# A change to a kernel

A Trainium2 kernel in raw Bass. Each change is traced through the code before it is run; then its result is given, and at the end why.

## The inputs

From the reference program:

~~~python
kernel_name = 'mk_conv_seq_d4_conv_nhwc768_r2_fec910'
~~~

The reference program's inputs, by name, type and shape:

~~~text
x: float32 [2, 64, 64, 384]
L0_conv_w1: float32 [2, 8, 48, 48]
L0_conv_b1: float32 [2, 8, 48]
L0_conv_w2: float32 [2, 8, 48, 48]
L0_conv_b2: float32 [2, 8, 48]
L1_conv_w1: float32 [2, 8, 48, 48]
L1_conv_b1: float32 [2, 8, 48]
L1_conv_w2: float32 [2, 8, 48, 48]
L1_conv_b2: float32 [2, 8, 48]
L2_conv_w1: float32 [8, 48, 48, 2]
L2_conv_b1: float32 [8, 48, 2]
L2_conv_w2: float32 [8, 48, 48, 2]
L2_conv_b2: float32 [8, 48, 2]
L3_conv_w1: float32 [2, 8, 48, 48]
L3_conv_b1: float32 [2, 8, 48]
L3_conv_w2: float32 [2, 8, 48, 48]
L3_conv_b2: float32 [2, 8, 48]
~~~

## The kernel

This version passes the check below. Parts that the changes do not touch are left out, as marked.

~~~python
import numpy as np
B, H, W, C = 2, 64, 64, 384
NB = 8
BS = C // NB
P = 128
NT = C // P
HP = H // 2
KW = W // 2 + 1
Q = 64
TOK = H * W
MODES = KW * H
BANK = 512
# ... lines 13 to 19 left out
PASS_GROUPS = len(GROUPS)
# ... lines 21 to 25 left out
STEPS = 2 * PASS_STEPS
ALL_STEPS = B * STEPS
ALL_GROUPS = PASSES * PASS_GROUPS
STEP_COLS = 2 * H * max(GROUPS)
ITEMS = 2 * PASS_GROUPS
# ... lines 31 to 37 left out
Y_SLOTS = 3
# ... lines 39 to 45 left out
A_ROUNDS, C_ROUNDS = ALL_STEPS + 6, ALL_STEPS + L3_LAG + 3
# ... lines 47 to 69 left out
def order():
    o = [("S1", 0, v) for v in range(S1_UNITS)]
    for r in range(A_ROUNDS):
        if r < ALL_STEPS:
            o += [("S2", r)]
        if 0 <= r - 4 < ALL_STEPS:
# ... lines 76 to 82 left out
        if 0 <= r - 1 < ALL_STEPS:
# ... lines 84 to 86 left out
        if 0 <= r - 2 < ALL_STEPS:
# ... lines 88 to 96 left out
        if 0 <= r - ALL_STEPS - 4 < 2:
            o += [("CF", 0, r - ALL_STEPS - 4)]
# ... lines 99 to 102 left out
    for z in range(1, ITEMS + 2):
        if z < ITEMS:
            o += [("H1", z, 0), ("H1", z, 1)]
        if z < ITEMS:
            if 2 <= z + 1 < ITEMS:
# ... lines 108 to 111 left out
        if z < ITEMS:
            o += [("H1", z, 2), ("H1", z, 3)]
            if 2 <= z + 1 < ITEMS:
# ... lines 115 to 117 left out
        if z < ITEMS:
            o += [("H2", z, 1)]
    for r in range(C_ROUNDS):
        if r < ALL_STEPS:
# ... lines 122 to 124 left out
        if 0 <= r - L3_LAG < ALL_STEPS:
            o += [("3L3", r - L3_LAG)]
        if r < ALL_STEPS:
# ... lines 128 to 131 left out
        if 0 <= r - L3_LAG < ALL_STEPS:
            o += [("4L3", r - L3_LAG)]
        if 0 <= r - L3_LAG - 1 < ALL_STEPS:
# ... lines 135 to 144 left out
        self.vec, self.act, v, a = {}, {}, 0, 0
# ... lines 146 to 219 left out
def build(nc, x, consts, fwd_c_dram, inv_c_dram, conv_w3, conv_w4, conv_bias, l1_w3, l1_bias, l1_q, l1_e, l1_t,
# ... lines 221 to 229 left out
    with ctx:
        def sb(name, n):
            return ctx.enter_context(nc.sbuf_tensor(name, [P, n], F32))
        def sem(name):
            return ctx.enter_context(nc.semaphore(name))
# ... lines 235 to 314 left out
        def y(m, side):
            n = 2 * 2 * H * GROUPS[m // 2]
            at = m % Y_SLOTS * 4 * STEP_COLS + side * n
            return RX[0:FOLD_ROWS + 1, at:at + n].rearrange("p (t k a h) -> p t k a h", t=2, a=2, h=H)
        def plane(m, side, a):
            return y(m, side)[:, :, :, a]
        def in_region(region, at, sizes):
            views = []
            for n in sizes:
                views.append(region[:, at:at + n])
                at += n
            return views
        fwd_c = RF[0:FOLD_ROWS + 1, :]
        uv0, uv1, v3, v4, inv_c = in_region(RG, 0, [4 * N, 4 * N, V3, V4, INV])
        assert 8 * N + V3 + V4 + INV <= G_COLS
        an1, s_sum0, s_sum1 = in_region(RG, G_COLS, [PAIRS * N] * 3)
        assert 3 * PAIRS * N <= G_COLS
        an0, kf0, c0, c1 = in_region(RX, b_at, [PAIRS * N, PAIRS * N, N, N])
        assert Y_SLOTS * 4 * STEP_COLS <= BM_AT and b_at + 2 * PAIRS * N + 2 * N <= BM_AT + BM_SLOTS * BM_COLS
        kf1, r0, r1 = in_region(RD, 0, [PAIRS * N] * 3)
        assert 3 * PAIRS * N <= (D_SLOTS + TURN_SLOTS) * TURN_COLS
        raw0, s0, s1 = in_region(RA, 0, [PAIRS * N] * 3)
        assert 3 * PAIRS * N <= A_SLOTS * STEP_COLS
        rc0, rc1 = in_region(RN, W3 + W4 + NB, [N, N])
        assert W3 + W4 + NB + 2 * N <= AN_SLOTS * MODES
        fwd_c_view = fwd_c.rearrange("p (t f m r) -> p t f m r", t=2, f=2, r=P)
        inv_c_view = inv_c.rearrange("p (m f c) -> p m f c", m=2, f=2)
        v3_view = v3.rearrange("p (s g r) -> p s g r", s=2, r=ROWS)
        v4_view = v4.rearrange("p (b r) -> p b r", r=HALF)
        def by_pair(a):
            return a.rearrange("p (g n) -> p g n", n=N)
        uv = [a.rearrange("p (f t n) -> p f t n", f=2, t=2) for a in (uv0, uv1)]
        cos_part = [c0, c1]
        cos_sum = [rc0, rc1]
        kf = [by_pair(a) for a in (kf0, kf1)]
        result = [a.rearrange("p (t s n) -> p t s n", t=2, s=2) for a in (r0, r1)]
        an = [by_pair(a) for a in (an0, an1)]
        raw = by_pair(raw0)
        s_of = [a.rearrange("p (f g n) -> p f g n", f=2, g=2) for a in (s0, s1)]
        s_sum = [a.rearrange("p (f g n) -> p f g n", f=2, g=2) for a in (s_sum0, s_sum1)]
        prep, prep_at, at = {}, {}, 0
        for name, n in (("va0", NB // 2 * BS), ("va1", NB // 2 * BS), ("vn0", NB // 2 * BS), ("vn1", NB // 2 * BS),
                        ("vas", NB // 2 * BS), ("vad", NB // 2 * BS), ("vns", NB // 2 * BS), ("vnd", NB // 2 * BS),
                        ("v", V3), ("q0", NB * ROWS), ("q1", NB * ROWS), ("q", NB * ROWS),
                        ("e0", NB * BS), ("e1", NB * BS), ("d", NB * BS), ("e", NB * BS),
                        ("t0", NB * BS), ("t1", NB * BS), ("w4", V4)):
            prep[name] = RG[:, at:at + n]
            prep_at[name] = at
            at += n
        assert at <= 2 * G_COLS
        psum = ctx.enter_context(nc.psum_tensor("psum", [P, UNITS * UNIT], F32))
        def unit(key):
            at = plan.unit[key] % UNITS * UNIT
            return psum[:, at:at + UNIT]
        def banks(key):
            return unit(key).rearrange("p (a n) -> p a n", a=2)
        filled = sem("filled")
        vec_emptied = sem("vec_emptied")
        act_emptied = sem("act_emptied")
        dft_w_loaded = sem("dft_w_loaded")
        consts_loaded = sem("consts_loaded")
        lambda_set = sem("lambda_set")
        pads_zeroed = sem("pads_zeroed")
        x_loaded = [sem(f"x_loaded{k}") for k in range(X_PARTS)]
        stage_stored = [sem(f"stage_stored{s}") for s in range(STAGE_SLOTS)]
        first_stage_stored = [sem(f"first_stage_stored{k}") for k in range(X_PARTS)]
        bm_loaded = [sem(f"bm_loaded{s}") for s in range(BM_SLOTS)]
        turned_stored = [sem(f"turned_stored{s}") for s in range(TURN_SLOTS)]
        g_loaded = [sem(f"g_loaded{s}") for s in range(2)]
        prep_loaded = sem("prep_loaded")
        prep_zeroed = sem("prep_zeroed")
        prep_step = sem("prep_step")
        prep_stored = sem("prep_stored")
        conv_loaded = [sem(f"conv_loaded{n}") for n in range(3)]
        conv_signed = sem("conv_signed")
        fwd_loaded = sem("fwd_loaded")
        mix_loaded = sem("mix_loaded")
        folded = sem("folded")
        updated = sem("updated")
        modes_stored = [sem(f"modes_stored{s}") for s in range(A_SLOTS)]
        flipped_stored = [sem(f"flipped_stored{s}") for s in range(AN_SLOTS)]
# ... lines 396 to 401 stand in the diff
        s_folded = sem("s_folded")
        s_joined = sem("s_joined")
        result_stored = [sem(f"result_stored{b}") for b in range(B)]
        modes_loaded = [sem(f"modes_loaded{s}") for s in range(C_SLOTS)]
        update_loaded = [sem(f"update_loaded{s}") for s in range(R_SLOTS)]
        out_stored = [sem(f"out_stored{s}") for s in range(OUT_SLOTS)]
        def wait_filled(eng, key):
            eng.wait_ge(filled, plan.unit[key] + 1)
        def wait_emptied(eng, key):
            if key in plan.vec:
                eng.wait_ge(vec_emptied, plan.vec[key])
            if key in plan.act:
                eng.wait_ge(act_emptied, plan.act[key])
        def wait_modes_stored(eng, s):
            eng.wait_ge(modes_stored[s % A_SLOTS], 32 * (s // A_SLOTS + 1))
        def wait_last_modes_stored(eng):
            for s in range(ALL_STEPS - A_SLOTS, ALL_STEPS):
                wait_modes_stored(eng, s)
        def wait_stage_stored(eng, p, k):
            m = p * X_PARTS + k
            halves = sum(n % STAGE_SLOTS == m % STAGE_SLOTS for n in range(min(m + 1, X_PARTS)))
            eng.wait_ge(stage_stored[m % STAGE_SLOTS], 64 * (m // STAGE_SLOTS + 1) - 32 * halves)
            if p == 0:
                eng.wait_ge(first_stage_stored[k], 32)
        def wait_bm_loaded(eng, e):
            eng.wait_ge(bm_loaded[e % BM_SLOTS], 16 * (e // BM_SLOTS + 1))
        def wait_turned_stored(eng, e):
            eng.wait_ge(turned_stored[e % TURN_SLOTS], 64 * (e // TURN_SLOTS + 1))
        def g_uses(p):
            return sum(16 * (8 if m == 2 * PASSES - 1 else 1) for m in range(p % 2, p + 1, 2))
        def wait_flipped_stored(eng, p, g):
            m = p * PASS_PAIRS + g
            eng.wait_ge(flipped_stored[m % AN_SLOTS], 16 * (m // AN_SLOTS + 1))
        def spectrum_rows(b):
            c0 = b * BS + (b >= NB // 2)
            return slice(c0, c0 + BS)
        def updates_a(s):
            return s + 1
        def c_updates():
            counts, k = {}, ALL_STEPS
            for r in range(ALL_STEPS + L3_LAG):
                if r == 0:
                    for s in (0, 1):
                        k += 1
                        counts["J", s] = k
                if r + 2 < ALL_STEPS:
                    k += 1
                    counts["J", r + 2] = k
                if r < ALL_STEPS:
                    k += 1
                    counts["L2", r] = k
                if r >= L3_LAG:
                    k += 1
                    counts["L3", r - L3_LAG] = k
            return counts
        c_count = c_updates()
        def wait_updated_c(eng, *key):
            eng.wait_ge(updated, c_count[key])
        def edges_of(s):
            return 2 if step_of(s)[0] == 0 else 0
        def stage_views(p, k, x):
            at = (4 * k + x) * X_HP
            return (rows_along_w[p, at:at + X_HP].rearrange("y q r -> q y r"),
                    stage(p, k)[x * HP:(x + 1) * HP].rearrange("q (y r) -> q y r", r=PASS_ROWS))
        block = ctx.enter_context(nc.Block())
        @block.sync
        def _(sp):
            first, n_first = const_at["dft_w"]
            assert first == 0
            sp.dma_start(const[:, 0:n_first], consts[:, 0:n_first]).then_inc(dft_w_loaded, 16)
            def load_x(p, k):
                sp.dma_start(X(k), x[p, k]).then_inc(x_loaded[k], 16)
            def store_stage(p, k, parts):
                wait_emptied(sp, ("S1", p, 2 * k))
                wait_emptied(sp, ("S1", p, 2 * k + 1))
                for x in range(parts):
                    dst, src = stage_views(p, k, x)
                    sp.dma_start(dst, src).then_inc(stage_stored[(p * X_PARTS + k) % STAGE_SLOTS], 16)
            def load_bm(e):
                p, q, _, _ = group_of(e)
# ... lines 482 to 491 left out
            def wait_g_free(p):
# ... lines 493 to 496 left out
                elif p in (4, 5):
                    wait_filled(sp, ("CI", ITEMS - 1, 1))
# ... lines 499 to 528 left out
            def load_y(m):
                q, i = m // 2, m % 2
                if m >= Y_SLOTS:
                    sp.wait_ge(y_joined, 2 * B * ((m - Y_SLOTS) // 2 + 1))
# ... lines 533 to 535 left out
                loaded = y_loaded[m % Y_SLOTS]
# ... lines 537 to 542 left out
                at = m % Y_SLOTS * 4 * STEP_COLS
# ... lines 544 to 577 left out
                    k = r - first_transform_round(p)
                    if 0 <= k < X_PARTS:
                        store_stage(p, k, 4)
                        if p + 1 < PASSES:
                            load_x(p + 1, k)
                e = (r + 4) // 2
                if r % 2 == 0 and BM_SLOTS <= e < ALL_GROUPS:
                    wait_filled(sp, ("S2", 2 * (e - BM_SLOTS) + 1))
                    load_bm(e)
                for p in range(PASSES - 1):
                    if r == 10 * p + 16:
                        load_g(p)
                if r == 36:
                    sp.wait_ge(zero_stored, 16 * B)
                    for m in range(B):
                        load_y(m)
                if r == 38:
                    load_y(B)
                if r == 41:
                    wait_filled(sp, ("6A", 2, PASS_PAIRS - 1, FLIP_UNITS - 1))
                    sp.dma_start(v3, first_mix).then_inc(mix_loaded, 16)
                    sp.dma_start(v4[0:ROWS], second_mix).then_inc(mix_loaded, 16)
                    sp.dma_start(inv_c, inv_c_dram).then_inc(mix_loaded, 16)
                    for g in range(PASS_PAIRS):
                        wait_flipped_stored(sp, 1, g)
                    load_an(0)
            load_g(PASSES - 1)
            load_y(3)
            wait_filled(sp, ("S4", ALL_STEPS - 1))
            load_conv(1)
            wait_filled(sp, ("6A", PASSES - 1, PASS_PAIRS - 1, FLIP_UNITS - 1))
            for g in range(PASS_PAIRS):
                wait_flipped_stored(sp, PASSES - 1, g)
            load_an(1)
            load_conv(2)
            for z in range(ITEMS - 2):
                wait_filled(sp, ("H1", z, PAIRS - 1))
                load_an(z + 2)
                if z + 4 < ITEMS:
                    load_y(z + 4)
            def load_step(s):
                q, g, k0, nk = step_of(s)
                i = s // STEPS
                if s >= C_SLOTS:
                    wait_filled(sp, ("TC", s - C_SLOTS))
                dst = modes_c(s).rearrange("p (k a h) -> p k a h", a=2, h=H)
                for b in range(2):
                    sp.dma_start(dst[b * HALF:b * HALF + BS], spectrum[i, spectrum_rows(2 * g + b), k0:k0 + nk]
                                 ).then_inc(modes_loaded[s % C_SLOTS], 16)
                if s >= R_SLOTS:
                    wait_updated_c(sp, "J", s - R_SLOTS)
                sp.wait_ge(result_stored[i], 48 * (q + 1))
                dst = update_c(s).rearrange("p (a n) -> p a n", a=2)
                n0, cols = k0 * H, nk * H
                for b in range(2):
                    upper = g // 2
                    c0 = (2 * g + b) * BS - upper * (FOLD - 1)
                    rows = slice(b * HALF, b * HALF + BS)
                    for a in range(2):
                        sp.dma_start(dst[rows, a], update[i, a ^ upper, c0:c0 + BS, n0:n0 + cols]
                                     ).then_inc(update_loaded[s % R_SLOTS], 16)
            sp.wait_ge(y_joined, 2 * ITEMS)
            for r in range(-5, C_ROUNDS):
                if r + 5 < ALL_STEPS:
                    load_step(r + 5)
                e = (r - L3_LAG - 4) // 2
                if r % 2 == 0 and 0 <= e < ALL_GROUPS:
                    for part in range(2):
                        wait_emptied(sp, ("5C", e, part))
                    store_turned(ALL_GROUPS + e)
                for p in range(PASSES):
                    if p < PASSES - 1 and r == 10 * p + 15:
                        load_g(PASSES + p)
                    elif p == PASSES - 1 and r == 10 * p + 11:
                        load_g_part(PASSES + p, 0)
            load_g_part(2 * PASSES - 1, 1)
        @block.gpsimd
        def _(pool):
            def store_an(p, g):
                wait_emptied(pool, ("6A", p, g, FLIP_UNITS - 1))
# ... lines 658 to 663 stand in the diff
                nc.gpsimd.memset(pad, 0.0).then_inc(pads_zeroed, 1)
            zeros = RN[0:KW, 0:2 * H]
            nc.gpsimd.memset(zeros, 0.0).then_inc(zero_set, 1)
            pool.wait_ge(zero_set, 1)
            for i in range(B):
                pool.dma_start(spectrum[i, FOLD].rearrange("k a h -> k (a h)"), zeros).then_inc(zero_stored, 16)
            for k in range(X_PARTS):
                wait_emptied(pool, ("S1", 0, 2 * k))
                wait_emptied(pool, ("S1", 0, 2 * k + 1))
                for x in range(2, 4):
                    dst, src = stage_views(0, k, x)
                    pool.dma_start(dst, src).then_inc(first_stage_stored[k], 16)
            nc.gpsimd.memset(prep["w4"][0:ROWS], 0.0).then_inc(prep_zeroed, 1)
            nc.gpsimd.memset(prep["v"], 0.0).then_inc(prep_zeroed, 1)
            for r in range(A_ROUNDS):
                s = r - 3
                if 0 <= s < ALL_STEPS:
                    i, (q, g, k0, nk) = s // STEPS, step_of(s)
                    stored = modes_stored[s % A_SLOTS]
                    src = modes_a(s).rearrange("p (k a h) -> p k a h", a=2, h=H)
                    pool.wait_ge(updated, updates_a(s))
                    for b in range(2):
                        pool.dma_start(spectrum[i, spectrum_rows(2 * g + b), k0:k0 + nk], src[b * HALF:b * HALF + BS]
                                       ).then_inc(stored, 16)
                if r == PREP_ROUND + 1:
                    pool.wait_ge(prep_step, PREP_STEPS)
                    pool.dma_start(first_mix, prep["v"]).then_inc(prep_stored, 16)
                    pool.dma_start(second_mix, prep["w4"][0:ROWS]).then_inc(prep_stored, 16)
                for p in range(PASSES - 1):
# ... lines 693 to 701 stand in the diff
                    wait_emptied(pool, ("CI", z, t))
                for sign in range(2):
                    dst = update[b, sign, 0:FOLD, n0:n0 + n].rearrange("(t p) n -> p t n", t=2)
                    pool.dma_start(dst, result[b][0:FOLD_ROWS, :, sign, 0:n]).then_inc(result_stored[b], 16)
                last = update[b, :, FOLD:FOLD + 1, n0:n0 + n].rearrange("s c n -> c s n")
                pool.dma_start(last, result[b][FOLD_ROWS:FOLD_ROWS + 1, 1, :, 0:n]).then_inc(result_stored[b], 16)
            for p in range(PASSES):
                for k in range(X_PARTS):
                    wait_emptied(pool, ("6C", p, 2 * k))
                    wait_emptied(pool, ("6C", p, 2 * k + 1))
                    pool.dma_start(out[p, k], out_slot(p, k)).then_inc(out_stored[(p * X_PARTS + k) % OUT_SLOTS], 16)
            for s in range(OUT_SLOTS):
                pool.wait_ge(out_stored[s], 16 * (PASSES * X_PARTS // OUT_SLOTS))
        @block.tensor
        def _(pe):
            def take(key):
                at = plan.unit[key]
                if at >= UNITS:
                    wait_emptied(pe, plan.order[at - UNITS])
                return unit(key)
            def s1(p, v):
                key, k = ("S1", p, v), v // 2
                if v % 2 == 0:
                    pe.wait_ge(x_loaded[k], 16 * (p + 1))
                bank = take(key)
                n = 2 * PASS_C
                for to in range(2):
                    at = (to * X_HP // 2 + v % 2 * 2) * PASS_C
                    for j in range(2):
                        rows = slice(j * HALF, (j + 1) * HALF)
                        mm = nc.tensor.matmul(bank[to * HALF:(to + 1) * HALF, j * BANK:j * BANK + n], dft_w[rows],
                                              X(k)[rows, at:at + n], start=True, stop=True)
                mm.then_inc(filled, 1)
            def prep_product():
                bank = take(("PR",))
                pe.wait_ge(prep_step, PREP_OPERANDS)
                for b in range(NB):
                    mm = nc.tensor.matmul(bank[0:ROWS, b * BS:(b + 1) * BS], prep["q"][0:BS, b * ROWS:(b + 1) * ROWS],
                                          prep["e"][0:BS, b * BS:(b + 1) * BS], start=True, stop=True)
                mm.then_inc(filled, 1)
            def s2(s):
                key, e = ("S2", s), s // PASS_PAIRS
                _, g, k0, nk = step_of(s)
                bank = take(key)
                if s == 0:
                    pe.wait_ge(consts_loaded, 16)
                if s % PASS_PAIRS == 0:
                    wait_bm_loaded(pe, e)
                cols = slice(g % PASS_PAIRS * ROWS, (g % PASS_PAIRS + 1) * ROWS)
                for k in range(nk):
                    at, of = (max(k - 1, 0), k + 1 if k < 2 else 0) if k0 == 0 else (k, 0)
                    mm = nc.tensor.matmul(bank[0:ROWS, k * P:(k + 1) * P], Bm(e)[:, at, cols], dft_h[:, of * P:(of + 1) * P],
                                          start=True, stop=True)
                mm.then_inc(filled, 1)
            def mix_first(key, layer, n, src):
                _, g, _, nk = step_of(n)
                bank = take(key)
                src = src.rearrange("p (k a h) -> p k a h", a=2, h=H)
                for a in range(2):
                    for b in range(2):
                        rows = slice(b * HALF, b * HALF + BS)
                        dst = bank[0:ROWS, b * BANK:b * BANK + nk * H].rearrange("p (k h) -> p k h", h=H)
                        mm = nc.tensor.matmul(dst, w3[layer][rows, a, g], src[rows, :, a], start=a == 0, stop=a == 1)
                mm.then_inc(filled, 1)
            def mix_second(key, layer, n, slot, first):
                _, g, _, nk = step_of(n)
                bank = take(key)
                wait_emptied(pe, first)
                for a in range(2):
                    for b in range(2):
                        mm = nc.tensor.matmul(bank[b * HALF:(b + 1) * HALF, a * BANK:a * BANK + nk * H],
                                              w4[layer][0:ROWS, g, b, a],
                                              hidden(slot)[0:ROWS, b * N:b * N + nk * H],
                                              start=True, stop=True)
                mm.then_inc(filled, 1)
            def turn(key, n, src):
                nk = step_of(n)[3]
                bank = take(key)
                for k in range(nk):
                    mm = nc.tensor.transpose(bank[:, k * P:k * P + ROWS], src[0:ROWS, k * P:(k + 1) * P],
# ... lines 782 to 1109 left out
        def _(vec):
# ... lines 1111 to 1114 left out
            def fold(re, im):
# ... lines 1116 to 1120 left out
                nc.vector.tensor_tensor(zr[:, :, 1:H], re[:, :, 1:H], re[:, :, H - 1:0:-1], ALU.add)
# ... lines 1122 to 1125 left out
            def add_to(modes, s, src, edges, edge_scale):
# ... lines 1127 to 1130 left out
                k = slice(edges, nk)
                if edges:
                    fold(src[:, 0, 0:edges], src[:, 1, 0:edges])
                last = nc.vector.tensor_tensor(m[:, :, k], m[:, :, k], src[:, :, k], ALU.add)
                if edges:
                    vec.wait_ge(folded, folds_done)
                    for a in range(2):
                        z = folds[0:ROWS, a * edges * H:(a + 1) * edges * H].rearrange("p (k h) -> p k h", h=H)
                        last = nc.vector.scalar_tensor_tensor(out=m[:, a, 0:edges], in0=z, scalar=edge_scale,
                                                              in1=m[:, a, 0:edges], op0=ALU.mult, op1=ALU.add)
                updates += 1
                if edges:
                    fold_added = updates
                last.then_inc(updated, 1)
            def shrink(key, n, slot):
                dst, src = o_views(key, n, slot)
                vec.wait_ge(act_emptied, plan.act[key])
                nc.vector.scalar_tensor_tensor(out=dst, in0=src, scalar=LAMBDA / 64 if key[0] == "S4" else LAMBDA, in1=dst, op0=ALU.add, op1=ALU.min
                                               ).then_inc(vec_emptied, 1)
            def join(s):
                vec.wait_ge(modes_loaded[s % C_SLOTS], 32 * (s // C_SLOTS + 1))
                vec.wait_ge(update_loaded[s % R_SLOTS], 64 * (s // R_SLOTS + 1))
                add_to(modes_c(s), s, update_c(s), edges_of(s), 1.0)
            def step(ins):
                nonlocal steps
                steps += 1
                ins.then_inc(prep_step, 1)
            def after_steps():
                vec.wait_ge(prep_step, steps)
            def blocks(name, r, n=P):
                return prep[name][0:n].rearrange("p (b r) -> p b r", r=r)
            def prepare_q():
                vec.wait_ge(prep_loaded, 64)
                q0, q1, q = (blocks(n, ROWS, BS) for n in ("q0", "q1", "q"))
                step(nc.vector.tensor_tensor(q[:, :, 0:HALF], q0[:, :, 0:HALF], q1[:, :, 0:HALF], ALU.add))
                step(nc.vector.tensor_tensor(q[:, :, HALF:], q0[:, :, HALF:], q1[:, :, HALF:], ALU.subtract))
            def prepare_e():
                step(nc.vector.tensor_tensor(prep["e"][0:BS], prep["e0"][0:BS], prep["e1"][0:BS], ALU.subtract))
                for x0, x1, total, diff in (("va0", "va1", "vas", "vad"), ("vn0", "vn1", "vns", "vnd")):
                    step(nc.vector.tensor_tensor(prep[total], prep[x0], prep[x1], ALU.add))
                    step(nc.vector.tensor_tensor(prep[diff], prep[x0], prep[x1], ALU.subtract))
            def halve_q():
                after_steps()
                q = blocks("q", ROWS, BS)
                step(nc.vector.tensor_scalar(q[:, :, 0:BS], q[:, :, 0:BS], 0.5, None, ALU.mult))
                step(nc.vector.tensor_scalar(q[:, :, HALF:], q[:, :, HALF:], 0.5, None, ALU.mult))
            def finish_e():
                step(nc.vector.scalar_tensor_tensor(out=prep["e"][0:BS], in0=prep["e"][0:BS], scalar=0.5,
                                                    in1=prep["d"][0:BS], op0=ALU.mult, op1=ALU.add))
                assert steps == PREP_OPERANDS
                step(nc.vector.tensor_tensor(prep["t0"][0:ROWS], prep["t0"][0:ROWS], prep["t1"][0:ROWS], ALU.add))
            def halve_v():
                vec.wait_ge(prep_zeroed, 2)
                v = prep["v"].rearrange("p (s g r) -> p s g r", s=2, r=ROWS)
                vas, vad, vns, vnd = (blocks(n, BS) for n in ("vas", "vad", "vns", "vnd"))
                for s, lo, part in ((0, 0, vas), (0, HALF, vad), (1, 0, vnd), (1, HALF, vns)):
                    step(nc.vector.tensor_scalar(v[:, s, :, lo:lo + BS], part, 0.5, None, ALU.mult))
            def halve_t():
                after_steps()
                step(nc.vector.tensor_scalar(prep["t0"][HALF:ROWS], prep["t0"][HALF:ROWS], 0.5, None, ALU.mult))
            def finish_prep(key):
                wait_filled(vec, key)
                after_steps()
                w4_new = blocks("w4", HALF, ROWS)
                low, up = w4_new[:, 0:NB // 2, 0:BS], w4_new[:, NB // 2:, 1:BS + 1]
                src = unit(key)[0:ROWS, 0:NB * BS].rearrange("p (b c) -> p b c", c=BS)
                nc.vector.tensor_copy(low, src[:, 0:NB // 2])
                nc.vector.tensor_copy(up, src[:, NB // 2:]).then_inc(vec_emptied, 1)
                vec.wait_ge(vec_emptied, plan.vec[key])
                t = blocks("t0", BS, ROWS)
                step(nc.vector.tensor_tensor(low, low, t[:, 0:NB // 2], ALU.add))
                step(nc.vector.tensor_tensor(up, up, t[:, NB // 2:], ALU.add))
                assert steps == PREP_STEPS
            def sign(layer):
                vec.wait_ge(conv_loaded[layer], 64 if layer == 0 else 48)
                part = w3[layer][:, 1, :, 0:BS]
                nc.vector.tensor_scalar(part, part, -1.0, None, ALU.mult).then_inc(conv_signed, 1)
                if layer == 0:
                    whole = conv_at[0][0:ROWS, W3:W3 + W4]
                    nc.vector.tensor_scalar(whole, whole, 1 / 64, None, ALU.mult).then_inc(conv_signed, 1)
# ... lines 1211 to 1228 stand in the diff
                                            ).then_inc(y_joined, 1)
            def fold_s(z):
                vec.wait_ge(vec_emptied, plan.vec["H2", z, 1])
                n = GROUPS[z // 2] * H
                for f, op in enumerate((ALU.add, ALU.subtract)):
                    nc.vector.tensor_tensor(s_of[z % 2][:, f, :, 0:n], raw[:, 0:2, 0:n], raw[:, 2:4, 0:n], op
                                            ).then_inc(s_folded, 1)
            def join_s(q):
                vec.wait_ge(s_folded, 2 * B * (q + 1))
                n = GROUPS[q] * H
                for d, op in enumerate((ALU.add, ALU.subtract)):
                    for f in range(2):
                        nc.vector.tensor_tensor(s_sum[d][:, f, :, 0:n], s_of[0][:, f, :, 0:n], s_of[1][:, f, :, 0:n], op
                                                ).then_inc(s_joined, 1)
            nc.vector.memset(small[:, 0:1], -LAMBDA).then_inc(lambda_set, 1)
            nc.vector.memset(small[:, 1:2], -LAMBDA / 64).then_inc(lambda_set, 1)
            for key in plan.order:
                stage = key[0]
                if key not in plan.vec:
                    continue
                if stage == "S1":
                    wait_stage_free(vec, key)
                    wait_filled(vec, key)
                    copy(*s1_views(key, 1)).then_inc(vec_emptied, 1)
                    if key == ("S1", 0, S1_UNITS - 1):
                        sign(0)
                elif stage == "PR":
                    finish_prep(key)
                elif stage == "S4":
                    _, s = key
                    shrink(key, s, s % 2)
                    vec.wait_ge(vec_emptied, plan.vec[key])
                    add_to(modes_a(s), s, shrunk(s % 2, step_of(s)[3]), edges_of(s), 0.5)
                    if s == 2:
                        prepare_q()
                    elif s == 3:
                        prepare_e()
                    elif s == 4:
                        halve_q()
                    elif s == 5:
                        finish_e()
                    elif s == 6:
                        halve_v()
                    elif s == 7:
                        halve_t()
                elif stage == "TA":
                    _, s = key
                    e = s // PASS_PAIRS
                    if e >= D_SLOTS:
                        wait_filled(vec, ("5A", e - D_SLOTS, 1))
# ... lines 1279 to 1288 stand in the diff
                    elif s == ALL_STEPS - 1:
                        join_images(1)
                elif stage in ("5A", "5C"):
                    at = 0 if stage == "5A" else ALL_GROUPS
                    wait_turn_free(vec, at + key[1])
                    wait_filled(vec, key)
                    copy(*s5_views(key, 1, at)).then_inc(vec_emptied, 1)
                elif stage == "6A":
                    wait_an_free(vec, key)
# ... lines 1298 to 1307 stand in the diff
                elif stage == "CF":
                    _, z, h = key
                    n = GROUPS[z // 2] * H
                    vec.wait_ge(act_emptied, plan.act[key])
                    src = banks(key)[:, 1, 0:n]
                    nc.vector.tensor_tensor(kf[z % 2][:, h, 0:n], cos_part[h][:, 0:n], src, ALU.subtract)
                    nc.vector.tensor_tensor(kf[z % 2][:, 2 + h, 0:n], cos_part[h][:, 0:n], src, ALU.add
                                            ).then_inc(vec_emptied, 1)
# ... lines 1316 to 1323 stand in the diff
                    n = GROUPS[q] * H
                    r = shrunk(h, GROUPS[q]).rearrange("p (a n) -> p a n", a=2)
                    if z == 0 and h == 0:
                        wait_last_modes_stored(vec)
                    if z > 0 and h == 0:
                        vec.wait_ge(s_folded, 2 * z)
                    vec.wait_ge(act_emptied, plan.act[key])
                    nc.vector.scalar_tensor_tensor(out=raw[:, 2 * h:2 * h + 2, 0:n], in0=banks(key)[:, :, 0:n], scalar=LAMBDA,
                                                   in1=r, op0=ALU.add, op1=ALU.min).then_inc(vec_emptied, 1)
                    if h == 1:
                        fold_s(z)
                        if b == 1:
                            join_s(q)
                        if z == 1:
                            sign(1)
                            sign(2)
# ... lines 1340 to 1349 stand in the diff
                    n = GROUPS[q] * H
                    rows = slice(0, FOLD_ROWS + h)
                    if q > 0 and h == 0:
                        vec.wait_ge(result_stored[b], 48 * q)
                    if z == 0 and h == 0:
                        for e in (ALL_GROUPS - 2, ALL_GROUPS - 1):
                            wait_turned_stored(vec, e)
                    vec.wait_ge(act_emptied, plan.act[key])
                    src = banks(key)[rows, 1, 0:n]
                    nc.vector.tensor_tensor(result[b][rows, h, 0, 0:n], cos_sum[h][rows, 0:n], src, ALU.subtract)
                    nc.vector.tensor_tensor(result[b][rows, h, 1, 0:n], cos_sum[h][rows, 0:n], src, ALU.add
                                            ).then_inc(vec_emptied, 1)
                    if h == 0 and z % 2 == 0 and z + 4 < ITEMS:
                        join_images(z + 4)
                    elif h == 0 and z % 2 == 1 and z + 5 < ITEMS:
                        sum_planes(z + 5)
                elif stage == "4L2":
                    _, s = key
                    if s == 0:
                        join(0)
                        join(1)
                    shrink(key, s, 0)
                    if s + 2 < ALL_STEPS:
                        join(s + 2)
                    vec.wait_ge(vec_emptied, plan.vec[key])
                    add_to(modes_c(s), s, shrunk(0, step_of(s)[3]), edges_of(s), 0.5)
                elif stage == "4L3":
                    _, s = key
                    shrink(key, s, 1)
                    vec.wait_ge(vec_emptied, plan.vec[key])
                    add_to(modes_c(s), s, shrunk(1, step_of(s)[3]), 0, None)
                elif stage == "6C":
                    wait_out_free(vec, key)
                    wait_filled(vec, key)
                    copy(*s6c_views(key, 1)).then_inc(vec_emptied, 1)
def places():
    return np.concatenate([np.arange(FOLD), C - np.arange(1, FOLD + 1)])
def in_places(w1, b1, w2, b2):
    at = places().reshape(NB, BS)
    block, inner = at[:, 0] // BS, at % BS
    def matrix(w):
        return np.stack([w[:, b][:, i][:, :, i] for b, i in zip(block, inner)], 1)
    def vector(b1):
        return np.stack([b1[:, b][:, i] for b, i in zip(block, inner)], 1)
    return matrix(w1), vector(b1), matrix(w2), vector(b2)
def lay_out_conv(w1, b1, w2, b2):
    w1, b1, w2, b2 = in_places(w1, b1, w2, b2)
    w3 = np.zeros((2, HALF, 2, PAIRS, ROWS), np.float32)
    w4 = np.zeros((ROWS, PAIRS, 2, 2, HALF), np.float32)
    bias = np.zeros((ROWS, NB), np.float32)
    for b in range(NB):
        for a, first, second in ((0, 0, 1), (1, 1, 0)):
            w3[b % 2, 0:BS, a, b // 2, 0:BS] = w1[first, b]
            w3[b % 2, 0:BS, a, b // 2, HALF:] = w1[second, b]
            lo = a * HALF
            w4[lo:lo + BS, b // 2, b % 2, 0, 0:BS] = w2[first, b]
            w4[lo:lo + BS, b // 2, b % 2, 1, 0:BS] = w2[second, b]
            bias[lo:lo + BS, b] = b1[a, b]
            w4[BS, b // 2, b % 2, a, 0:BS] = b2[a, b]
    bias[BS] = 1.0
    return w3.reshape(P, -1), w4.reshape(ROWS, -1), bias
def lay_out_hartley(w1, b1, w2, b2):
    w1, b1, w2, b2 = in_places(w1, b1, w2, b2)
    first = np.zeros((2, 2, 2, HALF, PAIRS, BS), np.float32)
    bias = np.zeros((ROWS, NB), np.float32)
    q = np.zeros((2, BS, NB, ROWS), np.float32)
    e = np.zeros((3, BS, NB, BS), np.float32)
    t = np.zeros((2, ROWS, NB, BS), np.float32)
    for b in range(NB):
        for n in range(2):
            lo = b // (NB // 2)
            first[0, n, b % 2, lo:lo + BS, b // 2] = w1[n, b]
            first[1, n, b % 2, 0:BS, b // 2] = w1[n, b]
            for r in (0, HALF):
                q[n, :, b, r:r + BS] = w2[n, b].T
            e[n, :, b] = w2[n, b]
            t[n, HALF:, b] = w2[n, b]
        bias[0:BS, b], bias[HALF:, b] = b1[0, b], b1[1, b]
        q[0, :, b, BS] = b2[0, b]
        t[0, BS, b] = b2[1, b]
# ... lines 1430 to 1473 left out
~~~

## The check

Each version is built for the chip and then run in the instruction-level simulator with its race detector on. The run must end, and the outputs must be finite and agree with the reference within bounds. A version can fail by a data race, a semaphore race, a deadlock, NaN or inf, wrong values, a read of memory that it has not written, or a refusal by the build. The simulator fills memory that was never written with NaN and refuses most reads of bytes that still belong to an earlier tile.

## Change 1, to the kernel above

~~~diff
--- before.py
+++ after.py
@@ -396,6 +396,7 @@
         zero_stored = sem("zero_stored")
         zero_set = sem("zero_set")
         y_loaded = [sem(f"y_loaded{s}") for s in range(Y_SLOTS)]
+        sides_summed = sem("sides_summed")
         y_summed = sem("y_summed")
         y_joined = sem("y_joined")
         an_loaded = [[sem(f"an_loaded{b}{half}") for half in range(2)] for b in range(2)]
@@ -658,6 +659,11 @@
                 c0 = p % 2 * PASS_C + g * (PASS_C // 2)
                 pool.dma_start(flipped[p // 2, c0:c0 + PASS_C // 2], AN(p, g)
                                ).then_inc(flipped_stored[(p * PASS_PAIRS + g) % AN_SLOTS], 16)
+            def sum_sides(m):
+                pool.wait_ge(y_loaded[m % Y_SLOTS], 96 * (m // Y_SLOTS + 1))
+                for a in range(2):
+                    nc.gpsimd.tensor_tensor(plane(m, 0, a), plane(m, 0, a), plane(m, 1, 1 - a), ALU.add
+                                            ).then_inc(sides_summed, 1)
             for m in range(STAGE_SLOTS):
                 at = STAGE_AT + m * STAGE_COLS
                 pad = RX[:, at:at + STAGE_COLS].rearrange("p (m r) -> p m r", r=ROWS)[:, :, BS:HALF]
@@ -693,9 +699,14 @@
                     if r == flip_round(p) + FLIP_UNITS:
                         for g in range(PASS_PAIRS):
                             store_an(p, g)
+                if r in (ALL_STEPS - 1, ALL_STEPS):
+                    sum_sides(r - ALL_STEPS + 1)
             for g in range(PASS_PAIRS):
+                sum_sides(2 + g)
                 store_an(PASSES - 1, g)
             for z in range(ITEMS):
+                if z + 4 < ITEMS:
+                    sum_sides(z + 4)
                 q, b = z // 2, z % 2
                 n0, n = sum(GROUPS[:q]) * H, GROUPS[q] * H
                 for t in range(2):
@@ -1211,18 +1222,13 @@
                     vec.wait_ge(conv_signed, 2)
                 part = w4[layer][HALF:ROWS, :, :, 0]
                 nc.vector.tensor_scalar(part, part, -1.0, None, ALU.mult).then_inc(conv_signed, 1)
-            def sum_sides(m):
-                vec.wait_ge(y_loaded[m % Y_SLOTS], 96 * (m // Y_SLOTS + 1))
-                for a in range(2):
-                    nc.vector.tensor_tensor(plane(m, 0, a), plane(m, 0, a), plane(m, 1, 1 - a), ALU.add
-                                            ).then_inc(y_summed, 1)
             def sum_planes(m):
-                vec.wait_ge(y_summed, 4 * m + 2)
+                vec.wait_ge(sides_summed, 2 * m + 2)
                 for f, op in enumerate((ALU.add, ALU.subtract)):
                     nc.vector.tensor_tensor(plane(m, 1, f), plane(m, 0, 0), plane(m, 0, 1), op).then_inc(y_summed, 1)
             def join_images(z):
                 q, d = z // 2, z % 2
-                vec.wait_ge(y_summed, 8 * (q + 1))
+                vec.wait_ge(y_summed, 4 * (q + 1))
                 for f in range(2):
                     dst = uv[d][0:FOLD_ROWS + 1, f, :, 0:GROUPS[q] * H].rearrange("p t (k h) -> p t k h", h=H)
                     nc.vector.tensor_tensor(dst, plane(2 * q, 1, f), plane(2 * q + 1, 1, f), (ALU.add, ALU.subtract)[d]
@@ -1279,10 +1285,8 @@
                     wait_filled(vec, key)
                     copy(*turn_views(key, 0)).then_inc(vec_emptied, 1)
                     if s == ALL_STEPS - 5:
-                        sum_sides(0)
                         sum_planes(0)
                     elif s == ALL_STEPS - 4:
-                        sum_sides(1)
                         sum_planes(1)
                     elif s == ALL_STEPS - 2:
                         join_images(0)
@@ -1298,10 +1302,8 @@
                     wait_filled(vec, key)
                     copy(*s6a_views(key, 1)).then_inc(vec_emptied, 1)
                     if key == ("6A", PASSES - 1, 0, 1):
-                        sum_sides(2)
                         sum_planes(2)
                     elif key == ("6A", PASSES - 1, 1, 1):
-                        sum_sides(3)
                         sum_planes(3)
                     elif key == ("6A", PASSES - 1, 1, 3):
                         join_images(2)
@@ -1316,8 +1318,6 @@
                     if h == 0 and 1 < z < ITEMS - 1:
                         if z % 2 == 0:
                             join_images(z + 1)
-                        elif z + 2 < ITEMS:
-                            sum_sides(z + 2)
                 elif stage == "H2":
                     _, z, h = key
                     q, b = z // 2, z % 2
@@ -1340,10 +1340,8 @@
                     if z > 0 and h == 0 and z + 3 < ITEMS:
                         if z % 2 == 0:
                             sum_planes(z + 3)
-                        else:
-                            sum_sides(z + 3)
-                            if z == 1:
-                                sum_planes(4)
+                        elif z == 1:
+                            sum_planes(4)
                 elif stage == "CI":
                     _, z, h = key
                     q, b = z // 2, z % 2
~~~

### Trace

1. The hunks, in the diff's order.
 - Semaphores: `sides_summed` is added.
 - gpsimd: a new `sum_sides(m)` waits on `y_loaded[m % Y_SLOTS]`, runs two in-place adds on `plane(m, 0, a)` in RX, and increments `sides_summed` by 2 in total.
 - gpsimd loops: calls for m = 0 and 1 at r = `ALL_STEPS - 1` and `ALL_STEPS`; m = 2 and 3 before the two `store_an(PASSES - 1, g)`; m = z + 4 at the head of each result-store trip z with z + 4 < ITEMS.
 - vector definitions: `sum_sides` is removed, `sum_planes` waits `sides_summed >= 2 * m + 2`, and `join_images` waits `y_summed >= 4 * (q + 1)`.
 - vector call sites: the `sum_sides` calls go from TA, 6A, CF (odd z, m = z + 2) and H2 (odd z, m = z + 3). The `sum_planes` calls stay where they were.

2. Sizes. `KW = 33`. A bank holds 512 fp32, and `mix_first` writes `nk * H` columns at `b * BANK`, so nk is at most 8. Covering 33 modes takes at least 5 groups, so `ITEMS = 2 * PASS_GROUPS` is at least 10. Trips with z + 4 < ITEMS therefore include z = 0 to 5.

3. Are the new adds legal on gpsimd? `plane` is a view of RX, allocated as fp32 SBUF by `sb`, and all operands start at partition 0. There is no PSUM operand. The two instructions write different planes (0,0) and (0,1) and read (1,1) and (1,0). Neither reads the other's output, so the Trainium skill's GPSIMD warning, that consecutive Pool instructions are no barrier between Q7 cores, does not bite. Closed.

4. Data order. The first read of a loaded slot follows `pool.wait_ge(y_loaded[...], 96 * (m // Y_SLOTS + 1))`, a count that the vector engine used before. `sum_planes` overwrites `plane(m, 1, f)`, which `sum_sides` reads. The wait of 2m + 2 equals all gpsimd increments through m, so both adds have completed. For m = 0 that is 2; for m = 5 it is 12; for m = 9 it is 20. Closed.

5. Slot reuse. `load_y(m)` waits `y_joined >= 2 * B * ((m - Y_SLOTS) // 2 + 1)`: m = 3 needs 4, m = 5 needs 8, m = 7 needs 12. A join follows the relevant `sum_planes`, which follows `sum_sides`, so the new gpsimd reads precede the reload through that chain. Closed.

6. The `y_summed` count. Each `sum_planes` now supplies the only 2 increments per m. Group q needs m up to 2q + 1, hence 2(2q + 2) = 4(q + 1). For q = 0 that is 4; for q = 2 it is 12. The changed constant agrees.

7. Can gpsimd stall in the A rounds? In round `ALL_STEPS - 1` it stores step `ALL_STEPS - 4`, then waits for y 0. Vector calls `sum_planes(0)` at TA `ALL_STEPS - 5`. The order entries for S4 and TA are left out, so their exact interleaving cannot be read. The offsets r-1, r-2 and r-4 in `order()` would fit S4 preceding that TA, but nothing printed proves it. This place stays open and carries no finding.

8. The middle calls. gpsimd runs sides 2, `store_an(3,0)`, sides 3, `store_an(3,1)`. Vector needs sides 2 at 6A unit (g 0, 1) and sides 3 at unit (g 1, 1). `store_an(3,0)` waits for 6A unit (g 0, last), so sides 3 is reachable if g is the outer order; those order lines are left out. `load_y(3)` needs `y_joined` 4, given by joins 0 and 1 at TA `ALL_STEPS - 2` and `ALL_STEPS - 1`, before the 6A work of the last pass. No cycle shows here.

9. The result loop on gpsimd, by hand:
 - z = 0: `sum_sides(4)`, then `wait_emptied(pool, ("CI", z, t))` for CI(0,0) and CI(0,1), then the result DMAs.
 - z = 1: `sum_sides(5)`, then the waits on CI(1,0) and CI(1,1).
 So the increments that take `sides_summed` from 10 to 12 are behind the completion of CI(0,1) on vector.

10. What does vector need before CI(0,1)? In the CI branch, after CI(0,0) the code runs `if h == 0 and z % 2 == 0 and z + 4 < ITEMS: join_images(z + 4)`, which is `join_images(4)`. With q = 2 it waits `y_summed >= 12`. That count requires `sum_planes` for m = 0 to 5, including `sum_planes(5)`.

11. Where is `sum_planes(5)`? The calls by number are 0 and 1 (TA), 2 and 3 (6A), z + 3 at H2(z,0) for even z, 4 at H2(1,0), and z + 5 at CI(z,0) for odd z. Number 5 comes only from H2(2,0). Its wait is `sides_summed >= 12`, which only gpsimd's `sum_sides(5)` can satisfy.

12. Question: might the order left out save it? Two cases exist.
 - H2(2,0) before CI(0,0): vector stops at H2(2,0) on `sides_summed >= 12`. gpsimd stops at z = 0 on CI(0,0), which vector has not reached.
 - CI(0,0) before H2(2,0): vector stops in `join_images(4)` on `y_summed >= 12`, because it must itself execute `sum_planes(5)` later. The kernel before the change would have stopped the same way with its threshold of 24, so this order is excluded by its passing.
 Could CI(0,1) precede CI(0,0)? At z = 0 the `wait_turned_stored` guard sits on `h == 0`, ahead of both writes to `result[b]`, so h = 0 likely comes first.

13. Did the old placement have this edge? `sum_sides(5)` stood on vector at CF(3,0), by `sum_sides(z + 2)`, and depended only on `y_loaded[2]` at 192. `load_y(5)` needs `y_joined` 8, which join 3 at CF(2,0) completes. It had no dependence on CI(0). The result-store waits added in front of it are new.

14. The other trips have the same shape. `sum_planes(7)` at H2(4,0) needs sides 7, which gpsimd issues at z = 3 after the waits on CI(2,·), while `join_images(6)` at CI(2,0) needs `sum_planes(7)`. The first block already stops the run.

15. Weighing. Operands, counts and slot reuse hold. The certain fault is the cycle: vector's `sum_planes(5)` waits for gpsimd's `sum_sides(5)`; gpsimd waits for CI(0,0) and CI(0,1) to be emptied; vector issues those only after `sum_planes(5)`. It exists on every timing, since each engine's waits block what follows in its own stream. The forecast is a hang in the Hartley items, before any output is stored.

Verdict before the run: it deadlocks (chance of passing: 4 in 100).

### Result

The version deadlocked.

~~~text
DeadlockException: Deadlock detected!
simulate(): machine quiescent with 8 timeline(s) still parked — deadlock:
  Core 0: DVE waits for PL, PL waits for DVE.
  Core 0: DVE is stuck at I-8393 (TensorTensor, kernel.py:1228): sides_summed (Sem151) is 10 and must be >= 12. PL I-1341 (TensorTensor, kernel.py:665) would add 1, but comes 5 instructions after I-1335, where PL is stuck; 9 more instructions would add to it.
  Core 0: PL is stuck at I-1335 (EventSemaphore, just before kernel.py:716): vec_emptied (Sem101) is 197 and must be >= 198. DVE I-8399 (TensorTensor, kernel.py:1358) would add 1, but comes 4 instructions after I-8393, where DVE is stuck; 199 more instructions would add to it.
  Core 0: ACT is stuck at I-6649 (Activation, kernel.py:1007): filled (Sem100) is 291 and must be >= 292. PE I-3635 (Matmult, kernel.py:882) would add 1, but comes 4 instructions after I-3631, where PE is stuck; 345 more instructions would add to it.
  Core 0: PE is stuck at I-3631 (EventSemaphore, just before kernel.py:882): vec_emptied (Sem101) is 197 and must be >= 198. DVE I-8399 (TensorTensor, kernel.py:1358) would add 1, but comes 4 instructions after I-8393, where DVE is stuck; 199 more instructions would add to it.
  Core 0: SP is stuck at I-546 (DMACopy, kernel.py:554): filled (Sem100) is 291 and must be >= 300. PE I-3635 (Matmult, kernel.py:882) would add 1, but comes 4 instructions after I-3631, where PE is stuck; 345 more instructions would add to it.
~~~

## Trying a fix

Steps 9 to 12 found this cycle. The message's DVE wait, `sides_summed` 10 against 12, is `sum_planes(5)`; PL's wait, `vec_emptied` 197 against 198, is CI(0,0), ahead of `sum_sides(5)`. Every trip z must issue sides z + 5 before its CI waits, with sides 4 before the loop.

~~~diff
--- before.py
+++ after.py
@@ -705,7 +705,8 @@
                 sum_sides(2 + g)
                 store_an(PASSES - 1, g)
+            sum_sides(4)
             for z in range(ITEMS):
-                if z + 4 < ITEMS:
-                    sum_sides(z + 4)
+                if z + 5 < ITEMS:
+                    sum_sides(z + 5)
                 q, b = z // 2, z % 2
                 n0, n = sum(GROUPS[:q]) * H, GROUPS[q] * H
~~~

Sides 5 then precede the waits on CI(0,0), and sides 7 and 9 those on CI(2,0) and CI(4,0); each m is still summed once, so all thresholds hold. The new risk is a `y_loaded` wait ahead of result stores: `load_y(7)` needs join 5 at CF(4,0), likely earlier than CI(2,0). Results of trip z - 1 are already issued by then. An ordering fault hidden in later items remains possible but seems unlikely. Chance of passing: 88 in 100.

The patched version passed the check.

The run confirms that the patched order completes with correct values; it was not run on a chip. The patch cures the cycle and keeps the adds on gpsimd. On gpsimd the stores of trip z now come after the load wait of y z + 5, where z + 5 < ITEMS. "Every trip z must issue sides z + 5" holds only where z + 5 < ITEMS. Placing CF(4,0) before CI(2,0) was a guess at left-out order lines.

## Why change 1 failed

The deciding rule comes from the code and the message: each engine meets its own waits in stream order, and here these waits form a cycle.

Before the change `sum_sides(5)` ran on vector in the CF branch at z = 3, needing only its load, so no result-store wait stood in front of it.

A chip would hang too (not run): the Trainium skill's page on debugging hangs lists an unsatisfiable set of semaphore waits as a cause.

The trace in hindsight. Steps 9 to 12 decided it and hold. The recount agrees for 2m + 2, 4(q + 1), the `y_joined` thresholds 4, 8 and 12, and the old threshold 24. Steps 7 and 8 left the order of S4, TA and 6A open because those lines are left out; the failing run got past sides 0 to 4, which settles them for it. Step 12 inferred the order of H2(2,0) and CI(0,0) without the printed order; the message confirms it, with a CI instruction behind the stuck `sum_planes`. Step 14's later cycle at m = 7 was not reached in the failing run; the patched version issues sides 7 at z = 2, before its CI waits. The odd trips have the same shape, which step 14 does not work out: `sum_planes(6)` at CI(1,0) stands ahead of CI(1,1) on vector, while the failing version issued sides 6 only after the wait on CI(1,1). Issuing each `sum_sides` of the loop one trip earlier mends these as well.

To carry over. When work moves to another engine's in-order stream, list the waits already in front of its new place and check that none needs an instruction the consumer issues only after that work. Do this per loop trip with the actual index, here m = 5 against the CI wait of trip 0.
